# A change to a kernel

A Trainium2 kernel in raw Bass. Each change is traced through the code before it is run; then its result is given, and at the end why.

## The inputs

From the reference program:

~~~python
kernel_name = 'mk_adaln_d1_jaxref_r8_4c51af'
~~~

The reference program's inputs, by name, type and shape:

~~~text
L0_attn_x: float32 [1, 2048, 256]
L0_attn_in_proj_w: float32 [1160, 256]
L0_attn_conv_w: float32 [640, 4]
L0_attn_conv_b: float32 [640]
L0_attn_dt_bias: float32 [8]
L0_attn_A_log: float32 [8]
L0_attn_D: float32 [8]
L0_attn_norm_w: float32 [512]
L0_attn_out_proj_w: float32 [256, 512]
L0_ffn_router_w: float32 [256, 64]
L0_ffn_router_bias: float32 [64]
L0_ffn_wg: float32 [64, 256, 64]
L0_ffn_wu: float32 [64, 256, 64]
L0_ffn_wd: float32 [64, 64, 256]
L0_ffn_swg: float32 [2, 256, 256]
L0_ffn_swu: float32 [2, 256, 256]
L0_ffn_swd: float32 [2, 256, 256]
L0_c: float32 [1, 256]
L0_wmod: float32 [256, 1536]
~~~

## The kernel

This version passes the check below. Parts that the changes do not touch are left out, as marked.

~~~python
from contextlib import ExitStack
import concourse.bass as bass
from concourse import mybir
F32 = mybir.dt.float32
I32 = mybir.dt.int32
U32 = mybir.dt.uint32
ALU = mybir.AluOpType
ACT = mybir.ActivationFunctionType
AX = mybir.AxisListType
P = 128
S = 2048
H = 256
KH = H // P
EI = 512
KE = EI // P
NH, HP, N = 8, 64, 64
# ... lines 17 to 20 left out
G2 = 2
GT = G2 * P
GROUPS = S // GT
TILES = S // P
# ... lines 25 to 36 left out
    def __init__(self, sem, per, ahead=1):
        self.sem, self.per, self.ahead = sem, per, ahead
# ... lines 39 to 45 left out
def build(nc, x, w_in, conv, rows8, norm_w, w_out, w_router, rbias, w_gu, w_d, w_sgu, w_sd, cvec, w_mod, d_cols, out):
    with ExitStack() as ctx:
        def sb(name, shape, dt=F32):
            return ctx.enter_context(nc.sbuf_tensor(name, shape, dt))
        def sem(name):
            return ctx.enter_context(nc.semaphore(name))
        events = []
        def event(name, per, ahead=1):
            events.append(Event(sem(name), per, ahead))
            return events[-1]
        def dma_event(name, dmas=1):
            return Event(sem(name), 16 * dmas, ahead=0)
        expert_in = nc.dram_tensor("expert_in", (NE * REGION, H), F32).ap()
# ... lines 59 to 63 left out
        x_all = sb("x_all", [P, TILES, H])
# ... lines 65 to 72 left out
        run = sb("run", [P, NE])
# ... lines 74 to 116 left out
        r8 = part(2, NH)
# ... lines 118 to 121 left out
        before = part(P)
# ... lines 123 to 127 left out
        c_in = part(KH)
# ... lines 129 to 160 left out
        x1 = part(G2, H)
# ... lines 162 to 165 left out
        h2 = part(G2, H)
        h2T = part(KH, GT)
        h2s = part(G2, H)
# ... lines 169 to 184 left out
        wm = arena[:, mod_at:mod_at + KH * 6 * H].rearrange("p (k n) -> p k n", k=KH)
# ... lines 186 to 199 left out
        xsT = part(KH, QT * P)
        aT = part(QT * P, rows=FF)
        rows_at = top[0]
        xsb = [part(QT, H) for _ in range(2)]
        top[0] = rows_at
        pk_i = part(TILES * TOP, dt=I32)
        st_i = part(TILES * TOP, dt=I32)
        n_i = part(TILES * TOP, dt=I32)
        st_f = part(TILES * TOP)
        n_f = part(TILES * TOP)
        back = part(TILES * TOP)
        inlast = part(TILES * TOP)
        pos2 = part(TILES * TOP, dt=U32)
        top[0] = 0
        third = {"of": gu, "size": NE * KH * P}
        yg = [part(G2 * TOP, H, **third) for _ in range(2)]
# ... lines 216 to 221 stand in the diff
        s_csilu = sem("c_silu_ready")
        s_modp = sem("mod_in_psum")
# ... lines 224 to 230 stand in the diff
        rstd1_ready = event("rstd1_ready", 1)
        z1_ready = event("z1_ready", 2)
        z1T_done = event("z1T_done", 1)
        hT_ready = event("hT_ready", 2)
        convp_done = event("convp_done", 3)
        cin_ready = event("cin_ready", 3)
        dts_ready = event("dts_ready", 1)
        halo_saved = event("halo_saved", 1)
        tap_done = event("tap_done", CJ * (TAPS - 1))
        gatep_done = event("gatep_done", 2)
        xc_ready = event("xc_ready", 3)
        gs_ready = event("gs_ready", 2)
        dtx_ready = event("dtx_ready", 2)
        dte_ready = event("dte_ready", 2)
        dt_ready = event("dt_ready", 2)
        am_ready = event("am_ready", 2)
# ... lines 247 to 254 left out
        xdt_ready = event("xdt_ready", 2)
        xdd_ready = event("xdd_ready", 2)
        tap0_done = event("tap0_done", CJ)
        yd_done = event("yd_done", 2)
        yo_done = event("yo_done", 2)
        sn_done = event("sn_done", 2)
        smul_done = event("state_scaled", 2)
        state_ready = event("state_ready", 2)
        y1_done = event("y1_done", 2)
        y2_done = event("y2_done", 2)
        yf_done = event("yf_done", 2)
        ssq_ready = event("ssq_ready", 2)
        vy_ready = event("vy_ready", 1)
        rstdy_ready = event("rstdy_ready", 1)
        yT_done = event("yT_done", 2)
        yTs_ready = event("yTs_ready", 2)
# ... lines 271 to 276 stand in the diff
        rstd2_ready = event("rstd2_ready", 1)
        h2_step = event("h2_step", 4)
        h2_ready = event("h2_ready", 2)
        h2T_done = event("h2T_done", 1)
        h2T_ready = event("h2T_ready", 1)
        h2T_kept = event("h2T_kept", 1)
        lg_done = event("lg_done", 1)
        lgs_ready = event("lgs_ready", 1)
        lb_ready = event("lb_ready", 1)
        nm_ready = event("nm_ready", 1)
        el_ready = event("el_ready", 2)
        m8_ready = event("m8_ready", 2)
        ix_ready = event("ix_ready", 2)
        ixf_ready = event("ixf_ready", 1)
        oh_ready = event("oh_ready", 1)
        mask_ready = event("mask_ready", 1)
# ... lines 293 to 296 left out
        h2s_ready = event("h2_rows_copied", 1)
        run_ready = event("run_ready", 2)
        scattered = dma_event("scattered", G2 * TOP)
        rows_free = event("scattered_rows_free", 1)
# ... lines 301 to 305 left out
        s_fill = sem("padding_filled")
        s_wd = sem("down_loaded")
        s_wsh = sem("shared_loaded")
        s_zero = sem("zeros_ready")
# ... lines 310 to 336 left out
        def wait(eng, ev, g, k=None):
            count = ev.at(g, k)
            if not isinstance(count, int) or count > 0:
                eng.wait_ge(ev.sem, count)
        def wait_alone(eng, ev, g, k=None):
            eng.wait_ge(ev.sem, ev.at(g, k))
            eng.sem_inc(s_alone, 1)
        def staggered(eng, step):
            def at(i):
                step(*(g if 0 <= g < GROUPS else None for g in (i - 3, i - 2, i - 1, i, i + 1)))
            for i in range(-1, 3):
                at(i)
            with eng.Fori(3, GROUPS - 1) as i:
                step(i - 3, i - 2, i - 1, i, i + 1)
            for i in range(GROUPS - 1, GROUPS + 3):
                at(i)
        def tok(c):
            return slice(c * P, (c + 1) * P)
        @block.sync
# ... lines 356 to 372 stand in the diff
            with sp.Fori(0, GROUPS - 1) as g:
                wait(sp, scattered, g)
                sp.sem_inc(rows_free.sem, 1)
            L = GROUPS - 1
            wait(sp, gatep_done, L)
            wait(sp, halo_saved, L)
            wait(sp, xc_ready, L)
            sp.dma_start(wsh, w_sgu.rearrange("(k p) n -> p k n", p=P)).then_inc(s_wsh, 16)
            sp.dma_start(wsd, w_sd.rearrange("(k p) n -> p k n", p=P)).then_inc(s_wsh, 16)
            wait(sp, cw_steps, L)
            wait(sp, pos_ready, L)
            wait(sp, h2s_ready, L)
            wait(sp, run_ready, L)
            wait(sp, scattered, L)
            sp.dma_start(wd, w_d).then_inc(s_wd, 16)
            sp.wait_ge(s_tab, 1)
            def load(i, p):
                r = i * 2 + p
                rows = [sp.value_load(tab_i[0:1, bass.ds(r * QT + (XT + q), 1)], min_val=0, max_val=NE * REGION - P)
                        for q in range(2)]
                wait(sp, xsp_done, r - 2)
                for q in range(2):
                    sp.dma_start(xsb[p][:, q, :], expert_in[bass.ds(rows[q], P), :]).then_inc(xs_loaded[q][p].sem, 16)
            with sp.Fori(0, ROUNDS // 2) as i:
                for p in range(2):
                    load(i, p)
            with sp.Fori(0, GROUPS) as g:
                wait(sp, fin_ready, g)
                sp.dma_start(out[bass.ds(g * GT, GT), :].rearrange("(c p) d -> p c d", p=P), fin).then_inc(stored.sem, 16)
                wait(sp, stored, g)
                sp.sem_inc(fin_free.sem, 1)
        @block.gpsimd
        def _(pool):
# ... lines 406 to 409 left out
            pool_.memset(run[:], 0.0).then_inc(s_const, 1)
            pool_.memset(neg_half[:], -0.5).then_inc(s_const, 1)
            pool_.iota(iota_e[:], [[1, NE]], base=0, channel_multiplier=0,
                       allow_small_or_imprecise_dtypes=True).then_inc(s_const, 1)
            pool_.iota(iota8, [[0, 8], [1, NE]], base=0, channel_multiplier=0,
                       allow_small_or_imprecise_dtypes=True).then_inc(s_const, 1)
            pool.wait_ge(s_const, 6)
            pool_.affine_select(out=ident[:], in_=ident[:], compare_op=ALU.not_equal, fill=1.0, base=0,
                                pattern=[[-1, P]], channel_multiplier=1).then_inc(s_const, 1)
            pool_.affine_select(out=tri, in_=ones[:], compare_op=ALU.is_ge, fill=0.0, base=0,
                                pattern=[[1, P]], channel_multiplier=-1).then_inc(s_const, 1)
            pool_.affine_select(out=strict, in_=ones[:], compare_op=ALU.is_gt, fill=0.0, base=0,
                                pattern=[[-1, P]], channel_multiplier=1).then_inc(s_const, 1)
            pool_.affine_select(out=before, in_=ones[:], compare_op=ALU.is_gt, fill=0.0, base=0,
                                pattern=[[1, P]], channel_multiplier=-1).then_inc(s_const, 1)
# ... lines 425 to 434 stand in the diff
                pool_.tensor_tensor(rstd1, ve1, neg_half[:], ALU.pow).then_inc(rstd1_ready.sem, 1)
            def mix_inputs(g, c):
                wait(pool, dt_ready, g)
                if c:
                    wait(pool, seg_done, g, c)
                else:
                    wait(pool, seg_done, g - 1)
                pool_.tensor_tensor(am, bc(av[:, c, :], 2, P), bc(strict, 1, NH), ALU.mult).then_inc(am_ready.sem, 1)
            def mix_values(g, c):
                xs = xTs[:, c, :].rearrange("p (h d) -> p h d", d=HP)
                o = xdt[:, c, :].rearrange("p (h d) -> p h d", d=HP)
                wait(pool, xTs_ready, g, c + 1)
                wait(pool, yd_done, g - 1, c + 1)
                pool_.tensor_tensor(o, xs, bc(dt[:, c, :], 2, HP), ALU.mult).then_inc(xdt_ready.sem, 1)
                wait(pool, xdt_ready, g, c + 1)
# ... lines 450 to 454 left out
                wait(pool, y2_done, g, c + 1)
                wait(pool, gs_ready, g, c + 1)
                pool_.tensor_tensor(y[:, c, :], y[:, c, :], gs[:, c, :], ALU.mult).then_inc(yf_done.sem, 1)
            def rsqrt_rms(g):
                wait(pool, vy_ready, g)
                wait(pool, att_done, g - 1)
                pool_.tensor_tensor(rstdy, vy, neg_half[:], ALU.pow).then_inc(rstdy_ready.sem, 1)
            def rsqrt_route(g):
                wait(pool, ve2_ready, g)
                wait(pool, h2_step, g - 1)
                pool_.tensor_tensor(rstd2, ve2, neg_half[:], ALU.pow).then_inc(rstd2_ready.sem, 1)
            def count(g):
                wait(pool, rank_done, g)
                wait(pool, run_ready, g - 1)
                pool_.tensor_tensor(run[:], run[:], mask[:, 0, :], ALU.add).then_inc(run_ready.sem, 1)
# ... lines 470 to 475 stand in the diff
                    for k in range(TOP):
                        j = c * TOP + k
                        pool_.indirect_dma_start(expert_in, bass.IndirectOffsetOnAxis(ap=pos[:, j:j + 1], axis=0),
                                                 h2s[:, c, :], None).then_inc(scattered.sem, 16)
            def step(s, q, r, g, f):
                if g is not None:
                    mix_inputs(g, 0)
                    mix_inputs(g, 1)
                if s is not None:
                    count(s)
                if f is not None:
                    rsqrt_front(f)
                if r is not None:
                    rsqrt_rms(r)
                if g is not None:
                    mix_values(g, 0)
                    mix_values(g, 1)
                if s is not None:
                    scatter(s)
                if g is not None:
                    gate(g, 0)
                if r is not None:
                    rsqrt_route(r)
                if g is not None:
                    gate(g, 1)
            staggered(pool, step)
            pool.wait_ge(s_tab, 1)
            wait(pool, scattered, GROUPS - 1)
            def load(i, p):
                r = i * 2 + p
                rows = [pool.value_load(tab_i[0:1, bass.ds(r * QT + (XT + q), 1)], min_val=0, max_val=NE * REGION - P)
                        for q in (2, 3)]
                wait_alone(pool, xsp_done, r - 2)
                for q in (2, 3):
                    pool.dma_start(xsb[p][:, q, :], expert_in[bass.ds(rows[q - 2], P), :]).then_inc(xs_loaded[q][p].sem, 16)
            with pool.Fori(0, ROUNDS // 2) as i:
                for p in range(2):
                    load(i, p)
            pool.wait_ge(s_sel, 11)
            for p in range(2):
                wait(pool, ys_stored[p], ROUNDS // 2 - 1)
            for g in range(GROUPS):
                for c in range(G2):
                    for k in range(TOP):
                        j = c * TOP + k
                        at = (g * G2 + c) * TOP + k
                        if g >= 2:
                            wait(pool, comb_ready, g - 2, j + 1)
                        pool_.indirect_dma_start(yg[g % 2][:, j, :], None, expert_out[:, :],
                                                 bass.IndirectOffsetOnAxis(ap=pos2[:, at:at + 1], axis=0))\
                             .then_inc(gathered[j][g % 2].sem, 16)
        @block.scalar
# ... lines 528 to 537 stand in the diff
                for k in range(KH):
                    sc.activation(hT[:, k, :], B6[:, k * GT:(k + 1) * GT], ACT.Identity, bias=col1[:, k:k + 1],
                                  scale=col1[:, KH + k:KH + k + 1]).then_inc(hT_ready.sem, 1)
            def taps0(f, js):
                for j in js:
                    wait(a, cin_ready, f, j // 2 + 1)
                    wait(a, xc_ready, f - 1)
                    sc.activation(acc[:, j, :], cin[:, j, 0:GT], ACT.Identity, bias=cvw[:, j, TAPS:TAPS + 1],
                                  scale=cvw[:, j, 0:1]).then_inc(tap0_done.sem, 1)
            def front_conv_in(f):
                wait(a, halo_saved, f - 1)
                for n, b in enumerate((B7, B6)):
                    wait(a, convp_done, f, n + 1)
                    sc.activation(cin[:, 2 * n:2 * n + 2, TAPS - 1:], b[:, :].rearrange("p (j t) -> p j t", j=2),
                                  ACT.Copy).then_inc(cin_ready.sem, 1)
                    taps0(f, (2 * n, 2 * n + 1))
                wait(a, convp_done, f, 3)
                wait(a, dtx_ready, f - 1)
                sc.activation(cin[:, 4, TAPS - 1:], B7[:, 0:GT], ACT.Copy).then_inc(cin_ready.sem, 1)
                sc.activation(dts, B7[:, GT:GT + G2 * NH].rearrange("p (c h) -> p c h", c=G2), ACT.Copy)\
                  .then_inc(dts_ready.sem, 1)
                taps0(f, (4,))
            def front_silu(f):
# ... lines 561 to 564 left out
                sc.activation(xc, acc[:, 0:KE, :], ACT.Silu).then_inc(xc_ready.sem, 1)
                sc.activation(BT, acc[0:N, KE, :], ACT.Silu).then_inc(xc_ready.sem, 1)
                sc.activation(CT, acc[N:P, KE, :], ACT.Silu).then_inc(xc_ready.sem, 1)
                for c, b in enumerate((B6, B7)):
                    wait(a, gatep_done, f, c + 1)
                    wait(a, yf_done, f - 1, c + 1)
                    sc.activation(gs[:, c, :], b[:, :], ACT.Silu).then_inc(gs_ready.sem, 1)
            def front_exp(f):
                wait(a, dtx_ready, f)
                sc.activation(lnp, nab, ACT.Exp).then_inc(dte_ready.sem, 1)
            def front_ln(f):
                wait(a, dte_ready, f, 1)
                sc.activation(lnp, lnp, ACT.Ln, bias=1.0).then_inc(dte_ready.sem, 1)
            def mix_small(g, c):
# ... lines 579 to 582 left out
                sc.activation(ed[:, c, :], B2[:, 0:3 * NH], ACT.Exp).then_inc(gb_ready.sem, 1)
                wait(a, gm_ready, g - 1, c + 1)
                wait(a, sn_done, g - 1, c + 1)
                sc.activation(gb[:, c, :], B2[:, P:2 * P + N], ACT.Copy).then_inc(gb_ready.sem, 1)
            def mix_xT(g, c):
                wait(a, xT_done, g, c + 1)
                wait(a, xdt_ready, g - 1, c + 1)
                sc.activation(xTs[:, c, :], B3[:, :], ACT.Copy).then_inc(xTs_ready.sem, 1)
            def mix_E(g, c):
                wait(a, seg_done, g, c + 1)
                wait(a, yd_done, g - 1, c + 1)
                sc.activation(E[c], wide[:, :].rearrange("p (h l) -> p h l", l=P), ACT.Exp).then_inc(E_ready.sem, 1)
            def mix_square(g, c):
                wait(a, yf_done, g, c + 1)
                wait(a, vy_ready, g - 1)
                if c:
                    wait(a, ssq_ready, g, c)
                else:
                    wait(a, ssq_ready, g - 1)
                sc.activation(junk, y[:, c, :], ACT.Square, accum_out=ssq[:, c:c + 1]).then_inc(ssq_ready.sem, 1)
            def mix_yT(g, c):
                wait(a, yT_done, g, c + 1)
                wait(a, op_done, g - 1, c + 1)
                sc.activation(yT[:, c, :], B3[:, :], ACT.Copy).then_inc(yTs_ready.sem, 1)
            def route_h2T(g):
                wait(a, lg_done, g - 1)
                wait(a, h2T_kept, g - 1)
                wait(a, h2T_done, g)
                sc.activation(h2T, B3[:, :].rearrange("p (k t) -> p k t", k=KH), ACT.Copy).then_inc(h2T_ready.sem, 1)
# ... lines 612 to 617 stand in the diff
                for c in range(G2):
                    sc.activation(el[:, c, :], lgs[:, c, :], ACT.Exp, bias=nm[:, c:c + 1]).then_inc(el_ready.sem, 1)
            def step(s, q, r, g, f):
                if g is not None:
                    mix_small(g, 0)
                    mix_xT(g, 0)
                    mix_E(g, 0)
                if r is not None:
                    mix_yT(r, 0)
                if g is not None:
                    mix_small(g, 1)
                if q is not None:
                    route_h2T(q)
                if g is not None:
                    mix_xT(g, 1)
                    mix_E(g, 1)
                if f is not None:
                    front_hT(f)
                if r is not None:
                    mix_yT(r, 1)
# ... lines 638 to 645 stand in the diff
                if f is not None:
                    front_ln(f)
                    front_silu(f)
                if g is not None:
                    mix_square(g, 1)
            staggered(a, step)
            def shared(g):
                for j in range(KS):
                    wait(a, shp_done, g, j + 1)
                    wait(a, hid_ready, g - 1, j + 1)
                    sc.activation(shg[:, j, :], up_bank[j][:, 0:GT], ACT.Silu).then_inc(shg_ready.sem, 1)
            wait(a, halo_saved, GROUPS - 1)
            wait(a, gatep_done, GROUPS - 1)
            for g in range(EARLY):
                shared(g)
            wait(a, scattered, GROUPS - 1)
            def x_copy(r):
                wait(a, xsp_done, r)
                wait(a, gup_done, r - 1)
                sc.activation(xsT[:, 0, :], wide[:, 0:QT * P], ACT.Copy).then_inc(xsT_ready.sem, 1)
            def store(i, p):
                r = i * 2 + p
                wait(a, ys_ready, r)
                a.dma_start(expert_out[bass.ds(r * (QT * P), QT * P), :].rearrange("(q p) d -> p q d", p=P), ysb[p])\
                 .then_inc(ys_stored[p].sem, 16)
            def round_(i, p, more=True):
# ... lines 672 to 674 left out
                sc.activation(sg, B2[:, :].rearrange("p (q f) -> p q f", q=QT)[:, :, 0:FF], ACT.Silu).then_inc(sg_ready.sem, 1)
                if more:
                    x_copy(r + 1)
            def rows_out(i, p):
# ... lines 679 to 681 left out
                sc.activation(ysb[p][:, 0:2, :], B4[:, :].rearrange("p (q d) -> p q d", q=2), ACT.Copy).then_inc(ys_ready.sem, 1)
# ... lines 683 to 699 left out
            with a.Fori(EARLY, GROUPS) as g:
                shared(g)
        @block.tensor
        def _(pe):
# ... lines 704 to 706 left out
            for n in range(2 * KH):
                for k in range(KH):
                    mm = te.matmul(B2[:, n:n + 1], wm[:, k, n * P:(n + 1) * P], c_silu[:, k:k + 1],
                                   start=(k == 0), stop=(k == KH - 1))
            mm.then_inc(s_modp, 4)
            for n, b in ((2, B4), (3, B5), (4, B6), (5, B7)):
                for k in range(KH):
                    mm = te.matmul(b[:, 0:H], c_silu[:, k:k + 1].broadcast_to([P, P]), wm[:, k, n * H:(n + 1) * H],
# ... lines 715 to 740 left out
            def front_gate(f, c):
                wait(pe, cin_ready, f, 2 + c)
                if c:
                    wait(pe, dts_ready, f)
                for k in range(KH):
                    mm = te.matmul((B6, B7)[c][:, :], hT[:, k, tok(c)], wi[:, k, 0:EI], start=(k == 0), stop=(k == KH - 1))
                mm.then_inc(gatep_done.sem, 1)
# ... lines 748 to 758 left out
            def mix_xT(g, c, r=None, q=None):
                if not c:
                    wait(pe, state_ready, g - 1)
                elif q is not None:
                    wait(pe, h2T_ready, q)
                elif r is not None:
# ... lines 765 to 779 left out
            def mix_y(g, c, r=None, q=None):
                wait(pe, M_ready, g, c + 1)
                wait(pe, xdt_ready, g, c + 1)
                if c:
                    wait(pe, y2_done, g, c)
                    wait(pe, y1_done, g, c)
                else:
                    wait(pe, att_done, g - 1)
                for j in range(KE):
                    te.matmul(B4[:, j * P:(j + 1) * P], xc[:, j, tok(c)], diag_d[:, j, :], start=(j == 0), stop=False)
                for h in range(NH):
                    mm = te.matmul(B4[:, h * HP:(h + 1) * HP], E[c][:, h, :], xdt[:, c, h * HP:(h + 1) * HP],
                                   start=False, stop=(h == NH - 1))
                mm.then_inc(yd_done.sem, 1)
                if c:
                    wait(pe, state_ready, g, c)
                else:
                    wait(pe, state_ready, g - 1)
                    if q is not None:
                        wait(pe, lgs_ready, q)
                te.matmul(B5[:, :], CT[:, tok(c)], state, start=True, stop=True).then_inc(yo_done.sem, 1)
                wait(pe, xdd_ready, g, c + 1)
                if not c and r is not None:
                    wait(pe, yTs_ready, r)
                elif not c:
                    wait(pe, xTs_ready, g)
                te.matmul(B3[0:N, :], gb[:, c, P:P + N], xdd[:, c, :], start=True, stop=True).then_inc(sn_done.sem, 1)
            def mix_yT(r, c, g, q):
                wait(pe, yf_done, r, c + 1)
                if g is not None:
                    wait(pe, xTs_ready, g, c + 1)
                elif c:
                    wait(pe, h2T_ready, q)
                else:
                    wait(pe, state_ready, r)
                for j in range(KE):
                    mm = te.transpose(B3[:, j * P:(j + 1) * P], y[:, c, j * P:(j + 1) * P], ident[:])
                mm.then_inc(yT_done.sem, 1)
# ... lines 818 to 826 left out
            def route_turn(q, r):
                wait(pe, h2_ready, q)
                if r is not None:
                    wait(pe, yTs_ready, r, 1)
                for k in range(KH):
                    for c in range(G2):
                        mm = te.transpose(B3[:, k * GT + c * P:k * GT + (c + 1) * P], h2[:, c, k * P:(k + 1) * P], ident[:])
                mm.then_inc(h2T_done.sem, 1)
            def route_logits(q):
                wait(pe, h2T_ready, q)
                wait(pe, ohr_ready, q - 1)
                if isinstance(q, int):
                    wait(pe, y1_done, min(q + 1, GROUPS - 1))
# ... lines 840 to 856 left out
            def step(s, q, r, g, f):
                if g is not None:
                    mix_small(g, 0)
                    mix_xT(g, 0)
                    mix_seg(g, 0)
                if r is not None:
                    mix_yT(r, 0, g, q)
                if g is not None:
                    mix_small(g, 1)
                if q is not None:
                    route_turn(q, r)
                if r is not None:
                    mix_out(r, 0)
                if g is not None:
                    mix_xT(g, 1, r, q)
# ... lines 872 to 881 stand in the diff
                if f is not None:
                    front_conv(f)
                if g is not None:
# ... lines 885 to 894 stand in the diff
                    wait(pe, hid_ready, g - 1, j + 1)
                    for u in range(2):
                        for k in range(KH):
                            mm = te.matmul(up_bank[j][:, u * GT:(u + 1) * GT], wsh[:, k, u * SH + j * P:u * SH + (j + 1) * P],
                                           h2T_all[:, k, bass.ds(g * GT, GT)], start=(k == 0), stop=(k == KH - 1))
                    mm.then_inc(shp_done.sem, 1)
                wait(pe, hid_ready, g)
                for c in range(G2):
                    wait(pe, shx_ready, g - 1, c + 1)
                    for j in range(KS):
                        mm = te.matmul(wide[:, c * 512:c * 512 + H], hid[:, j, tok(c)], wsd[:, j, :],
                                       start=(j == 0), stop=(j == KS - 1))
                    mm.then_inc(shd_done.sem, 1)
            wait(pe, run_ready, GROUPS - 1)
            wait(pe, ohr_ready, GROUPS - 1)
            te.matmul(B5[:, 0:NE], ones[:], run[:], start=True, stop=True).then_inc(s_count, 1)
            wait(pe, h2T_kept, GROUPS - 1)
# ... lines 912 to 927 left out
            def expert_of(r):
                return [pe.value_load(tab_i[0:1, bass.ds(r * QT + q, 1)], min_val=0, max_val=(NE - 1) * H) for q in range(QT)]
            def up(r, offs):
                wait(pe, xsT_ready, r)
                wait(pe, act_ready, r - 1)
                for q in range(QT):
                    for k in range(KH):
                        mm = te.matmul(B2[:, q * P:(q + 1) * P], xsT[:, k, q * P:(q + 1) * P],
                                       gu[:, bass.ds(offs[q] + k * P, P)], start=(k == 0), stop=(k == KH - 1))
                mm.then_inc(gup_done.sem, 1)
            def down(r, offs):
                wait(pe, aT_ready, r)
                wait(pe, ys_ready, r - 1)
                for q in range(QT):
                    mm = te.matmul((B4, B5)[q // 2][:, (q % 2) * H:(q % 2 + 1) * H], aT[:, q * P:(q + 1) * P],
                                   wd[0:FF, bass.ds(offs[q], H)], start=True, stop=True)
# ... lines 944 to 984 left out
            with pe.Fori(EARLY, GROUPS) as g:
                shared(g)
        @block.vector
        def _(dve):
# ... lines 989 to 992 left out
            dve.wait_ge(s_csilu, 2)
            ve.tensor_scalar(neg_a, neg_a, -1.0, None, ALU.mult).then_inc(s_mod, 1)
            dve.wait_ge(s_modp, 8)
            ve.tensor_copy(col1[:, 0:KH], B2[:, 0:KH]).then_inc(s_mod, 1)
            ve.tensor_scalar(col1[:, KH:2 * KH], B2[:, KH:2 * KH], 1.0, None, ALU.add).then_inc(s_mod, 1)
            ve.tensor_copy(sb_row, B5[:, 0:H]).then_inc(s_mod, 1)
            ve.tensor_scalar(cb_row, B6[:, 0:H], 1.0, None, ALU.add).then_inc(s_mod, 1)
            for n, (b, row, tmp) in enumerate(((B4, ga_row, z1[:, 0, :]), (B7, gb_row[:], z1[:, 1, :]))):
                v = 2 + 4 * n
                ve.tensor_copy(tmp, b[:, 0:H]).then_inc(s_vec, 1)
                dve.wait_ge(s_vec, v + 1)
                ve.scalar_tensor_tensor(out=row, in0=tmp, scalar=-1.0, in1=tmp, op0=ALU.mult, op1=ALU.max).then_inc(s_vec, 1)
                dve.wait_ge(s_vec, v + 2)
                ve.tensor_scalar(row, row, 0.25, None, ALU.max).then_inc(s_vec, 1)
                ve.tensor_scalar(tmp, tmp, 0.0, 2.0, ALU.is_ge, ALU.mult).then_inc(s_vec, 1)
# ... lines 1008 to 1014 stand in the diff
            for j in range(KE):
                ve.tensor_scalar(diag_d[:, j, :], ident[:], dcol[:, j:j + 1], None, ALU.mult).then_inc(s_mod, 1)
# ... lines 1017 to 1022 stand in the diff
                    wait_alone(dve, stats1, f, c + 1)
                    ve.bn_aggr(mv1[:, c, :], st6[:, c, :]).then_inc(mv1_ready.sem, 1)
                wait(dve, mv1_ready, f)
                wait(dve, rstd1_ready, f - 1)
                ve.tensor_scalar(ve1, mv1[:, :, 1], LN_EPS, None, ALU.add).then_inc(ve1_ready.sem, 1)
            def front_z(f):
                wait(dve, rstd1_ready, f)
                wait(dve, z1T_done, f - 1)
                for c in range(G2):
                    ve.tensor_scalar(z1[:, c, :], x_all[:, f * G2 + c, :], mv1[:, c, 0:1], rstd1[:, c:c + 1],
                                     ALU.subtract, ALU.mult).then_inc(z1_ready.sem, 1)
            def front_conv(f, js):
                for k in range(1, TAPS):
                    for n, j in enumerate(js):
                        if k == 1:
# ... lines 1038 to 1046 left out
            def front_dtx(f):
                wait(dve, dts_ready, f)
                wait(dve, dt_ready, f - 1)
                ve.tensor_tensor(dtx, dts, bc(r8[:, 0, :], 1, G2), ALU.add).then_inc(dtx_ready.sem, 1)
# ... lines 1051 to 1068 left out
            def mix_y(g, c):
                heads = lambda ap: ap.rearrange("p (h d) -> p h d", d=HP)
                wait(dve, yo_done, g, c + 1)
                wait(dve, yT_done, g - 1, c + 1)
                wait(dve, ssq_ready, g - 1, c + 1)
                ve.tensor_tensor(heads(y[:, c, :]), heads(B5[:, :]), bc(ed[:, c, 0:NH], 2, HP), ALU.mult)\
                  .then_inc(y1_done.sem, 1)
                ve.tensor_tensor(heads(state), heads(state), bc(ed[0:N, c, 2 * NH:], 2, HP), ALU.mult)\
                  .then_inc(smul_done.sem, 1)
                wait(dve, y1_done, g, c + 1)
                ve.tensor_tensor(y[:, c, :], y[:, c, :], B4[:, :], ALU.add).then_inc(y2_done.sem, 1)
                wait(dve, smul_done, g, c + 1)
                wait(dve, sn_done, g, c + 1)
                ve.tensor_tensor(state, state, B3[0:N, :], ALU.add).then_inc(state_ready.sem, 1)
            def mix_rms(g):
                wait(dve, ssq_ready, g)
                wait(dve, rstdy_ready, g - 1)
                ve.tensor_scalar(vy, ssq, 1.0 / EI, RMS_EPS, ALU.mult, ALU.add).then_inc(vy_ready.sem, 1)
            def mix_residual(g, c):
# ... lines 1088 to 1093 stand in the diff
                ve.tensor_tensor(x1[:, c, :], x1[:, c, :], x_all[:, g * G2 + c, :], ALU.add).then_inc(x1_ready.sem, 1)
            def route_stats(g):
# ... lines 1096 to 1102 stand in the diff
                wait(dve, mv2_ready, g)
                wait(dve, rstd2_ready, g - 1)
                ve.tensor_scalar(ve2, mv2[:, :, 1], LN_EPS, None, ALU.add).then_inc(ve2_ready.sem, 1)
            def route_norm(g):
                wait(dve, rstd2_ready, g)
                wait(dve, h2T_done, g - 1)
                wait(dve, h2s_ready, g - 1)
                for c in range(G2):
                    ve.tensor_scalar(h2[:, c, :], x1[:, c, :], mv2[:, c, 0:1], rstd2[:, c:c + 1],
                                     ALU.subtract, ALU.mult).then_inc(h2_step.sem, 1)
                for c in range(G2):
                    wait(dve, h2_step, g, c + 1)
                    ve.tensor_tensor(h2[:, c, :], h2[:, c, :], cb_row, ALU.mult).then_inc(h2_step.sem, 1)
                for c in range(G2):
                    wait(dve, h2_step, g, c + 3)
                    ve.tensor_tensor(h2[:, c, :], h2[:, c, :], sb_row, ALU.add).then_inc(h2_ready.sem, 1)
            def route(g):
# ... lines 1120 to 1136 left out
                ve.tensor_copy(idx_all[:, bass.ds(g * (G2 * TOP), G2 * TOP)], ixf)
# ... lines 1138 to 1140 left out
            def weigh(g):
# ... lines 1142 to 1147 left out
                wait(dve, cw_steps, g, 2)
                ve.tensor_reduce(csum, four(cw), AX.X, ALU.add).then_inc(cw_steps.sem, 1)
                wait(dve, cw_steps, g, 3)
                ve.reciprocal(rcs, csum).then_inc(cw_steps.sem, 1)
                wait(dve, cw_steps, g, 4)
                ve.tensor_tensor(four(cw_all[:, bass.ds(g * (G2 * TOP), G2 * TOP)]), four(cw), bc(rcs, 2, TOP), ALU.mult)\
                  .then_inc(cw_steps.sem, 1)
            def send(q):
                o4 = lambda ap: ap.rearrange("p (c k) e -> p c k e", c=G2)
                wait(dve, rank_done, q)
                ve.tensor_tensor(o4(ohr), o4(oh), bc(B5[:, 0:G2 * NE].rearrange("p (c e) -> p c e", c=G2), 2, TOP), ALU.mult)\
                  .then_inc(ohr_ready.sem, 1)
                wait(dve, ohr_ready, q)
                ve.tensor_reduce(rank, ohr, AX.X, ALU.add).then_inc(rank_ready.sem, 1)
                wait(dve, rank_ready, q)
                wait(dve, rows_free, q - 1)
# ... lines 1164 to 1171 stand in the diff
                if r is not None:
                    mix_rms(r)
                if q is not None:
                    route_norm(q)
                if g is not None:
                    mix_M(g, 0)
                if r is not None:
                    mix_residual(r, 0)
                if f is not None:
                    front_z(f)
                if g is not None:
                    mix_M(g, 1)
                if r is not None:
                    mix_residual(r, 1)
                if q is not None:
# ... lines 1187 to 1196 stand in the diff
                    front_dtx(f)
                    front_conv(f, (4,))
                    front_halo(f)
                if g is not None:
                    mix_y(g, 1)
                if f is not None:
                    front_dt(f)
                if q is not None:
                    send(q)
            staggered(dve, step)
            dve.wait_ge(s_count, 1)
            plan = [0]
            def planned(ins):
                plan[0] += 1
                ins.then_inc(s_plan, 1)
                dve.wait_ge(s_plan, plan[0])
# ... lines 1213 to 1233 left out
            ve.tensor_scalar(tab[:, 1:2], tab[:, 10:11], tab[:, 3:4], None, ALU.mult).then_inc(s_cols, 1)
            def shared_hidden(g):
                for j in range(KS):
                    wait(dve, shg_ready, g, j + 1)
                    wait(dve, shd_done, g - 1)
                    ve.tensor_tensor(hid[:, j, :], shg[:, j, :], up_bank[j][:, GT:], ALU.mult).then_inc(hid_ready.sem, 1)
            def shared_sum(g):
                for c in range(G2):
                    wait(dve, shd_done, g, c + 1)
                    wait(dve, base_ready, g - 1)
                    ve.tensor_tensor(sh_x[:, c, :], wide[:, c * 512:c * 512 + H], gb_row[:], ALU.mult)\
                      .then_inc(shx_ready.sem, 1)
                for c in range(G2):
                    wait(dve, shx_ready, g, c + 1)
                    ve.tensor_tensor(x_all[:, g * G2 + c, :], sh_x[:, c, :], x_all[:, g * G2 + c, :], ALU.add)\
                      .then_inc(base_ready.sem, 1)
# ... lines 1250 to 1255 stand in the diff
            for g in range(1, EARLY):
                shared_hidden(g)
                shared_sum(g)
            wait(dve, scattered, GROUPS - 1)
            def x_copy(r):
                wait(dve, xsp_done, r)
                wait(dve, gup_done, r - 1)
                ve.tensor_copy(xsT[:, 1, :], wide[:, QT * P:]).then_inc(xsT_ready.sem, 1)
            def choose(r, p):
                wait(dve, sel_steps, r - 1)
                ve.tensor_tensor(selw[0], bc(iota_e[:], 1, 2), bc(idx_all[:, bass.ds(r * 2, 2)], 2, NE), ALU.is_equal)\
                  .then_inc(sel_steps.sem, 1)
            def chosen(r, k):
                wait(dve, sel_steps, r, k)
                if k == 1:
                    ve.tensor_tensor(selw[1], selw[0], bc(pack[:], 1, 2), ALU.mult).then_inc(sel_steps.sem, 1)
                else:
                    ve.tensor_reduce(pk_all[:, bass.ds(r * 2, 2)], selw[1], AX.X, ALU.add).then_inc(sel_steps.sem, 1)
# ... lines 1274 to 1330 left out
            def gather(i, p):
                g = i * 2 + p
                for c in range(G2):
                    for k in range(TOP):
                        j = c * TOP + k
                        wait(dve, gathered[j][p], i)
                        if k:
                            wait(dve, comb_ready, g, j)
                            ve.scalar_tensor_tensor(out=comb[:, c, :], in0=yg[p][:, j, :],
                                                    scalar=cw_all[:, bass.ds(g * (G2 * TOP) + j, 1)],
                                                    in1=comb[:, c, :], op0=ALU.mult, op1=ALU.add).then_inc(comb_ready.sem, 1)
                        else:
                            wait(dve, fin_steps, g - 1)
                            ve.tensor_scalar(comb[:, c, :], yg[p][:, j, :], cw_all[:, bass.ds(g * (G2 * TOP) + j, 1)], None,
# ... lines 1345 to 1349 left out
                for c in range(G2):
                    wait(dve, fin_steps, g, c + 1)
                    ve.tensor_tensor(fin[:, c, :], fin[:, c, :], x_all[:, g * G2 + c, :], ALU.add).then_inc(fin_ready.sem, 1)
            with dve.Fori(EARLY // 2, GROUPS // 2) as i:
# ... lines 1354 to 1357 left out
            for i in range((GROUPS - EARLY) // 2, GROUPS // 2):
                for p in range(2):
                    gather(i, p)
def kernel(L0_attn_x, L0_attn_in_proj_w, L0_attn_conv_w, L0_attn_conv_b, L0_attn_dt_bias, L0_attn_A_log, L0_attn_D,
# ... lines 1362 to 1374 left out
    data = {
# ... lines 1376 to 1378 left out
        "rows8": np.stack([rows(v) for v in (L0_attn_dt_bias, L0_attn_A_log)], axis=1),
# ... lines 1380 to 1387 left out
        "cvec": columns(arr(L0_c)[0]),
        "w_mod": arr(L0_wmod),
# ... lines 1390 to 1397 left out
~~~

## The check

Each version is built for the chip and then run in the instruction-level simulator with its race detector on. The run must end, and the outputs must be finite and agree with the reference within bounds. A version can fail by a data race, a semaphore race, a deadlock, NaN or inf, wrong values, a read of memory that it has not written, or a refusal by the build. The simulator fills memory that was never written with NaN and refuses most reads of bytes that still belong to an earlier tile. The race detector takes semaphore waits and drains, with what follows from them, as order. Queue order serves between TensorE's matmuls and transposes, except in the row-tile case below; on another engine it does not order a compute instruction's write after an earlier compute instruction's read, whatever the distance. It also counts as data races, when nothing orders them, two engines on one PSUM bank and 32-partition quadrant, reads included; two matmuls from different row tiles of one tiling mode into one bank and quadrant; and two Pool instructions in which different Q7 cores both read or both write the same 16 partitions, the cores being counted from each operand's start partition. A wait on an engine's compute instruction covers its earlier compute instructions. Most reads of SBUF or PSUM bytes last written under another tensor's name are refused, padding included.

## Change 1, to the kernel above

~~~diff
--- before.py
+++ after.py
@@ -216,6 +216,7 @@
         comb = part(G2, H, **third)
         fin = part(G2, H, **third)
         s_x = sem("x_loaded")
+        s_c = sem("condition_loaded")
         s_w = sem("weights_loaded")
         s_const = sem("constants_made")
         s_vec = sem("vector_setup")
@@ -224,7 +225,7 @@
         s_mod = sem("mod_ready")
         s_gu = sem("gate_up_loaded")
         s_alone = sem("wait_alone")
-        NW = 12
+        NW = 7
         stats1 = event("stats1", 2)
         mv1_ready = event("mv1_ready", 2)
         ve1_ready = event("ve1_ready", 1)
@@ -271,6 +272,7 @@
         op_done = event("op_done", 2)
         att_done = event("att_done", 2)
         x1_ready = event("x1_ready", 2)
+        x1_kept = event("x1_kept", 1)
         stats2 = event("stats2", 2)
         mv2_ready = event("mv2_ready", 2)
         ve2_ready = event("ve2_ready", 1)
@@ -356,17 +358,19 @@
         def _(sp):
             for ev in events:
                 sp.sem_inc(ev.sem, ev.per * ev.ahead)
-            sp.dma_start(x_all[:], x.rearrange("(t p) d -> p t d", p=P)).then_inc(s_x, 16)
-            sp.dma_start(c_in, cvec).then_inc(s_w, 16)
-            sp.dma_start(wm, w_mod.rearrange("(k p) n -> p k n", p=P)).then_inc(s_w, 16)
+            x_tiles = x.rearrange("(t p) d -> p t d", p=P)
+            sp.dma_start(c_in, cvec).then_inc(s_c, 16)
+            sp.dma_start(r8, rows8).then_inc(s_c, 16)
+            sp.dma_start(wm, w_mod.rearrange("(k p) n -> p k n", p=P)).then_inc(s_c, 16)
+            sp.dma_start(x_all[:, 0:G2, :], x_tiles[:, 0:G2, :]).then_inc(s_x, 16)
             sp.dma_start(wi, w_in.rearrange("(k p) n -> p k n", p=P)).then_inc(s_w, 16)
             sp.dma_start(cvw, conv).then_inc(s_w, 16)
-            sp.dma_start(r8, rows8).then_inc(s_w, 16)
             sp.dma_start(nw, norm_w).then_inc(s_w, 16)
             sp.dma_start(wo, w_out.rearrange("(k p) n -> p k n", p=P)).then_inc(s_w, 16)
             sp.dma_start(wr, w_router.rearrange("(k p) n -> p k n", p=P)).then_inc(s_w, 16)
             sp.dma_start(rb, rbias).then_inc(s_w, 16)
             sp.dma_start(dcol, d_cols).then_inc(s_w, 16)
+            sp.dma_start(x_all[:, G2:, :], x_tiles[:, G2:, :]).then_inc(s_x, 16)
             sp.wait_ge(s_zero, 1)
             sp.dma_start(expert_in.rearrange("(e r) d -> r e d", e=NE)[0:P, :, :], bc(zeros[:], 1, NE)).then_inc(s_fill, 16)
             sp.dma_start(gu[:], w_gu).then_inc(s_gu, 16)
@@ -425,10 +429,8 @@
             pool_.iota(pidx[:], [[0, 1]], base=0, channel_multiplier=1,
                        allow_small_or_imprecise_dtypes=True).then_inc(s_const, 1)
             pool.wait_ge(s_const, 11)
-            pool.wait_ge(s_w, 16 * (NW - 2))
             pool.wait_ge(s_modp, 8)
             pool.wait_ge(s_mod, 3)
-            pool.wait_ge(s_fill, 16)
             def rsqrt_front(f):
                 wait(pool, ve1_ready, f)
                 wait(pool, z1_ready, f - 1)
@@ -470,6 +472,8 @@
                 wait(pool, run_ready, g, 1)
                 pool_.tensor_tensor(run[:], run[:], mask[:, 1, :], ALU.add).then_inc(run_ready.sem, 1)
             def scatter(g):
+                if isinstance(g, int) and g == 0:
+                    pool.wait_ge(s_fill, 16)
                 wait_alone(pool, pos_ready, g)
                 wait_alone(pool, h2s_ready, g)
                 for c in range(G2):
@@ -528,10 +532,11 @@
         def _(act_e):
             a = act_e
             sc = nc.scalar
-            a.wait_ge(s_w, 16 * (NW - 2))
+            a.wait_ge(s_c, 48)
             sc.activation(c_silu, c_in, ACT.Silu).then_inc(s_csilu, 1)
             sc.activation(neg_a, r8[:, 1, :], ACT.Exp).then_inc(s_csilu, 1)
             a.wait_ge(s_vec, 2)
+            a.wait_ge(s_w, 16 * NW)
             def front_hT(f):
                 wait(a, z1T_done, f)
                 wait(a, gatep_done, f - 1)
@@ -612,6 +617,13 @@
             def keep_h2T(g):
                 wait(a, h2T_ready, g)
                 sc.activation(h2T_all[:, :, bass.ds(g * GT, GT)], h2T, ACT.Copy).then_inc(h2T_kept.sem, 1)
+            def keep_x1(g):
+                wait(a, x1_ready, g)
+                sc.activation(x_all[:, bass.ds(g * G2, G2), :], x1, ACT.Copy).then_inc(x1_kept.sem, 1)
+            def copy_rows(q):
+                wait(a, h2_ready, q)
+                wait(a, rows_free, q - 1)
+                sc.activation(h2s, h2, ACT.Copy).then_inc(h2s_ready.sem, 1)
             def route_exp(g):
                 wait(a, nm_ready, g)
                 wait(a, cw_steps, g - 1)
@@ -638,8 +650,13 @@
                 if q is not None:
                     route_exp(q)
                     keep_h2T(q)
+                if r is not None:
+                    keep_x1(r)
                 if f is not None:
                     front_conv_in(f)
+                if q is not None:
+                    copy_rows(q)
+                if f is not None:
                     front_exp(f)
                 if g is not None:
                     mix_square(g, 0)
@@ -872,10 +889,11 @@
                     mix_seg(g, 1)
                 if f is not None:
                     front_zT(f)
+                if r is not None:
+                    mix_yT(r, 1, g, q)
                 if q is not None:
                     route_logits(q)
                 if r is not None:
-                    mix_yT(r, 1, g, q)
                     mix_out(r, 1)
                 if g is not None:
                     mix_y(g, 0, r, q)
@@ -885,10 +903,9 @@
                     mix_y(g, 1)
                 if f is not None:
                     front_gate(f, 0)
+                    front_gate(f, 1)
                 if q is not None:
                     send(q, g)
-                if f is not None:
-                    front_gate(f, 1)
             staggered(pe, step)
             def shared(g):
                 for j in range(KS):
@@ -1008,7 +1025,7 @@
                 dve.wait_ge(s_vec, v + 4)
                 ins = ve.scalar_tensor_tensor(out=row, in0=tmp, scalar=-1.0, in1=row, op0=ALU.add, op1=ALU.mult)
                 ins.then_inc(s_mod, 1)
-            dve.wait_ge(s_w, 16 * (NW - 2))
+            dve.wait_ge(s_w, 16 * NW)
             for j in range(KE):
                 ve.tensor_scalar(wo[:, j, :], wo[:, j, :], nw[:, j:j + 1], None, ALU.mult).then_inc(s_mod, 1)
             dve.wait_ge(s_const, 11)
@@ -1017,6 +1034,8 @@
             dve.wait_ge(s_mod, 15)
             dve.wait_ge(s_x, 16)
             def front_stats(f):
+                if isinstance(f, int) and f == 1:
+                    dve.wait_ge(s_x, 32)
                 for c in range(G2):
                     ve.bn_stats(st6[:, c, :], x_all[:, f * G2 + c, :]).then_inc(stats1.sem, 1)
                 for c in range(G2):
@@ -1088,6 +1107,7 @@
                 wait(dve, op_done, g, c + 1)
                 wait(dve, rstdy_ready, g)
                 wait(dve, h2_step, g - 1)
+                wait(dve, x1_kept, g - 1)
                 ve.scalar_tensor_tensor(out=x1[:, c, :], in0=B4[:, 0:H], scalar=rstdy[:, c:c + 1], in1=ga_row,
                                         op0=ALU.mult, op1=ALU.mult).then_inc(att_done.sem, 1)
                 wait(dve, att_done, g, c + 1)
@@ -1096,7 +1116,6 @@
                 for c in range(G2):
                     wait(dve, x1_ready, g, c + 1)
                     ve.bn_stats(st6b[:, c, :], x1[:, c, :]).then_inc(stats2.sem, 1)
-                    ve.tensor_copy(x_all[:, g * G2 + c, :], x1[:, c, :])
                 for c in range(G2):
                     wait_alone(dve, stats2, g, c + 1)
                     ve.bn_aggr(mv2[:, c, :], st6b[:, c, :]).then_inc(mv2_ready.sem, 1)
@@ -1164,8 +1183,6 @@
                 ve.scalar_tensor_tensor(out=pos, in0=ixf, scalar=float(REGION), in1=rank, op0=ALU.mult, op1=ALU.add)\
                   .then_inc(pos_ready.sem, 1)
                 ve.tensor_copy(rank_all[:, bass.ds(q * (G2 * TOP), G2 * TOP)], rank)
-                wait(dve, h2_ready, q)
-                ve.tensor_copy(h2s, h2).then_inc(h2s_ready.sem, 1)
             def step(s, q, r, g, f):
                 if f is not None:
                     front_stats(f)
@@ -1187,10 +1204,10 @@
                     route(q)
                 if r is not None:
                     route_stats(r)
+                if g is not None:
+                    mix_y(g, 0)
                 if q is not None:
                     weigh(q)
-                if g is not None:
-                    mix_y(g, 0)
                 if f is not None:
                     front_conv(f, (0, 1))
                     front_conv(f, (2, 3))
@@ -1250,6 +1267,7 @@
             wait(dve, xc_ready, GROUPS - 1)
             wait(dve, gatep_done, GROUPS - 1)
             shared_hidden(0)
+            wait(dve, x1_kept, GROUPS - 1)
             shared_sum(0)
             dve.wait_ge(s_tabp, 1)
             ve.tensor_copy(tab_i[0:1, :], B5[0:1, 0:2 * XT]).then_inc(s_tab, 1)
~~~

### Trace

1. Hunks in order.
 - New semaphore `s_c`; `NW` 12 to 7; new event `x1_kept` (per 1, ahead 1).
 - SP: `c_in`, `r8`, `wm` move to `s_c`. The `x_all` load becomes two DMAs, tiles 0:2 and 2:16, both on `s_x`.
 - Pool setup loses the waits on `s_w` and `s_fill`; `scatter` gains a conditional `s_fill` wait.
 - ACT setup waits `s_c` 48, and later `s_w` 112.
 - ACT gains `keep_x1` (x1 to `x_all`) and `copy_rows` (h2 to h2s), both called in `step`.
 - PE: `mix_yT(r, 1)` moves before `route_logits`; `front_gate(f, 1)` moves before `send`. Banks B3, B5, B7.
 - DVE: `s_w` 112; `s_x` 32 at f == 1; wait on `x1_kept` in `mix_residual`; the copies to `x_all` and `h2s` are removed; `mix_y(g, 0)` goes before `weigh`; `x1_kept` is waited before `shared_sum(0)`.

2. Weight counts. The old list on `s_w` holds ten DMAs: c_in, wm, wi, cvw, r8, nw, wo, wr, rb, dcol, so `16 * (NW - 2)` was 160. The new list is wi, cvw, nw, wo, wr, rb, dcol: seven, 112 = `16 * NW`. `s_c` has three, 48. Each of these waits asks for the full total of its semaphore, so no partial mix can meet it. The constant 12 in the version before, which the change replaces by 7, was harmless.

3. Who needs the moved loads? ACT reads `c_in` and `r8` after `s_c` 48. DVE waits `s_csilu` 2, which follows that wait, before `neg_a` and later `r8[:, 0, :]`. PE reads `wm` together with `c_silu`. Its opening lines 704 to 706 are left out, but any wait on `s_csilu` there inherits `s_c` 48. `wi` is first read in the front matmuls, after ACT's `hT_ready`, which follows `s_w` 112. The printed Pool bodies read no weights. Nothing printed fails here.

4. The split load of x. SP issues `sp.dma_start(x_all[:, 0:G2, :], ...).then_inc(s_x, 16)`, then seven weight DMAs, then `sp.dma_start(x_all[:, G2:, :], ...).then_inc(s_x, 16)`. No SP wait stands between them; the first SP wait is `sp.wait_ge(s_zero, 1)`, after both. So both DMAs can be in flight, and `s_x` can receive 16 from either.
 DVE then runs `dve.wait_ge(s_x, 16)` and calls `front_stats(0)`, which reads `x_all` tiles 0 and 1. Does 16 mean that the first DMA landed? The Trainium skill's DMA page says that a DMA's 16 are separate +1 writes from engines that finish independently, and that a threshold shared by two DMAs in flight can be met by the later one's completions. With, say, 12 increments from the first and 4 from the second, the wait passes while tiles 0 and 1 are incomplete.

5. Could another wait close step 4? DVE's earlier `s_w` 112 proves that the seven weight DMAs between them landed. Those use a different semaphore. The same page says that issue order on a queue is not completion order, and that an increment follows earlier writes of its own SDMA engine only. Both x loads have 128 partitions outermost and so spread over all 16 engines, and engine 3's +1 from the second load can stand in for engine 9's missing one from the first. The seven weight completions do cover earlier writes on engines they used, which makes stale data less likely, but the first load's increments and the second's remain unordered with respect to this wait. The wait at 16 can be met by different increments. Before the change `s_x` had a single DMA, so 16 was its full total. This is a semaphore race.

6. The second wait, `if isinstance(f, int) and f == 1: dve.wait_ge(s_x, 32)`. `staggered` calls `at(i)` for i = -1, 0, 1, 2 with Python integers, and f = i + 1. At i = 0, f is the integer 1, so the wait is emitted, and 32 is the full total. Tiles 2 to 15 are covered from there on.

7. The same idiom in `scatter`: `if isinstance(g, int) and g == 0: pool.wait_ge(s_fill, 16)`. Its argument is s = i - 3. GROUPS = 2048 / 256 = 8. The static calls with i = -1 to 2 give s = -4 to -1, so None. Group 0 comes in `eng.Fori(3, GROUPS - 1)` at i = 3, where the argument is the loop expression `i - 3`, not an int. The static tail, i = 7 to 10, gives s = 4 to 7. The wait is therefore never emitted.
 The fill writes rows 0 to 127 of each expert's region in `expert_in`; the scatters write rows `ixf * REGION + rank`, small ranks included. No printed line orders the fill before the scatters: SP waits neither on `s_fill` nor on anything derived from it. This is a second fault, a DRAM write against a write, reached only when group 0 is scattered.

8. `keep_x1`. It waits `x1_ready` of g, which `mix_residual` increments after reading `x_all[:, g*2+c]`, so the overwrite follows the read. Next group, `wait(dve, x1_kept, g - 1)` stands before x1 is rewritten. `wait(dve, x1_kept, GROUPS - 1)` stands before `shared_sum(0)` reads and rewrites `x_all`. The early SP `sem_inc(ev.sem, ev.per * ev.ahead)` provides the count for g - 1 = -1. Closed.

9. `copy_rows`. ACT waits `h2_ready` of q and `rows_free` of q - 1; the latter comes from SP after `scattered` of q - 1, which Pool issues in this same step as scatter(s). Before that Pool needs `xTs_ready` of g, given by ACT earlier in its step, and `pos_ready` of s, from DVE's previous step. No cycle appears. `route_norm` of the next group waits `h2s_ready`, so h2 is not overwritten too soon, and `scatter` waits `h2s_ready` too. The ACT operands are fp32 SBUF of equal shapes.

10. PE moves. `mix_yT(r, 1)` writes B3 after `xTs_ready` (g, 2); on ACT that copy comes after `route_h2T(q)`, so the h2T contents of B3 have been read. When g is None the wait on `h2T_ready` does the same. `front_gate(f, 1)` waits `cin_ready` 3 and `dts_ready`, the readers of B7; `send` uses B5. On ACT, `front_conv_in` is behind `route_exp(q)`, which needs DVE's `route(q)` and PE's earlier `route_logits`: no cycle. DVE's `mix_y(g, 0)` before `weigh` needs PE's mix_y, whose waits on DVE in the printed lines are for earlier DVE work only.

11. Weighing. The spots in steps 4 and 7 are both unordered on the printed code. The `s_x` wait is met first, before the first `front_stats`, and on its face is a wait that different increments can meet. The missing fill wait comes some steps later and would be a data race on `expert_in`. The forecast is a semaphore race on `s_x`, with the data race as the alternative if the two loads' increments were accepted as ordered.

Verdict before the run: it fails with a semaphore race (chance of passing: 5 in 100).

### Result

The version failed with a data race.

~~~text
RaceCondition: Single-core race (core 0)
WRITE(expert_in) without proper synchronization with prior op WRITE(expert_in) that updates padding_filled to 16, but this WRITE only waited on padding_filled >= 0. Both are SDMA packets (numbered per (queue, engine) ring, over the whole run, in the order their producers registered them): prior is packets on HWDGE queue of SP (qSPDynamicHW) engines 0,1,2,3,4,5,6,7,8,9,10,11,12,13,14,15 (#12 on engine 0); current is packet #0 on SWDGE queue 0 (qPoolDynamic) engine 0: different DMA queues, and nothing but a waited semaphore orders packets across queues. Remedy: wait the earlier DMA's semaphore b [cut]
Prior Instruction I-159 :  SP DMACopy wait:S[zeros_ready]>=1 out=[dt.float32@expert_in_set:[[256, 128], [557056, 64], [1, 256]]] in=[dt.float32@zeros_set:[[256, 128], [0, 64], [1, 256]]] queue=qSPDynamicHW mode=Copy oob_is_err=True cce_op=AluOpType.bypass single_packet=False ant_dge_precooked=True  update:S[padding_filled]+=16
Current Instruction I-516 :  PL DMACopy out=[dt.float32@expert_in_set:[[256, 139264], [1, 256]]] in=[dt.float32@arena_set+23008:[[25900, 128], [1, 256]], dt.uint32@arena_set+25630:[[25900, 128], [1, 1]], R[Pool_last_index_514]] queue=qPoolDynamic mode=Copy oob_is_err=True cce_op=AluOpType.bypass single_packet=False ant_dge_precooked=False  update:S[scattered]+=16
~~~

## Trying a fix

Step 7 found this fault. The prior write is SP's fill, I-159, raising `padding_filled` (`s_fill`) to 16; the current one is Pool's scatter I-516, whose wait counts as 0. The message is cut after its remedy. The scatter needs an unconditional wait, legal inside `Fori`. Step 4's shared `s_x` is mended too.

~~~diff
--- before.py
+++ after.py
@@ -218,4 +218,5 @@
         s_x = sem("x_loaded")
         s_c = sem("condition_loaded")
+        s_xr = sem("x_rest_loaded")
         s_w = sem("weights_loaded")
         s_const = sem("constants_made")
@@ -371,5 +372,5 @@
             sp.dma_start(rb, rbias).then_inc(s_w, 16)
             sp.dma_start(dcol, d_cols).then_inc(s_w, 16)
-            sp.dma_start(x_all[:, G2:, :], x_tiles[:, G2:, :]).then_inc(s_x, 16)
+            sp.dma_start(x_all[:, G2:, :], x_tiles[:, G2:, :]).then_inc(s_xr, 16)
             sp.wait_ge(s_zero, 1)
             sp.dma_start(expert_in.rearrange("(e r) d -> r e d", e=NE)[0:P, :, :], bc(zeros[:], 1, NE)).then_inc(s_fill, 16)
@@ -473,6 +474,5 @@
                 pool_.tensor_tensor(run[:], run[:], mask[:, 1, :], ALU.add).then_inc(run_ready.sem, 1)
             def scatter(g):
-                if isinstance(g, int) and g == 0:
-                    pool.wait_ge(s_fill, 16)
+                pool.wait_ge(s_fill, 16)
                 wait_alone(pool, pos_ready, g)
                 wait_alone(pool, h2s_ready, g)
@@ -1036,5 +1036,5 @@
             def front_stats(f):
                 if isinstance(f, int) and f == 1:
-                    dve.wait_ge(s_x, 32)
+                    dve.wait_ge(s_xr, 16)
                 for c in range(G2):
                     ve.bn_stats(st6[:, c, :], x_all[:, f * G2 + c, :]).then_inc(stats1.sem, 1)
~~~

Every scatter, the one for group 0 in the loop included, now follows a wait for the fill's full 16. The fill depends on `s_zero`, not on a scatter, so no cycle arises, and repeated waits stay satisfied. Each x load has its own full total of 16, and the static call at f == 1 still emits its wait. Remaining risks are one more semaphore and a fault in the reordered PE, ACT or DVE work that the first stop hid. Chance of passing: 80 in 100.

The patched version passed the check.

The run confirms that the unconditional wait cures the reported race; the patched version was not run on a chip. It keeps the overlap of the fill with the setup and the early steps, and repeats in later groups a wait already met. "Step 4's shared `s_x` is mended too" names no fault: the full wait on `s_w` already covered the first x load. No run tested the split into `s_xr` alone. The message is cut inside its remedy, not after it.

## Why change 1 failed

Before the change, the unconditional `pool.wait_ge(s_fill, 16)` in the Pool setup stood ahead of every scatter. The Trainium skill's DMA page gives the rule: only a waited completion semaphore at its full count orders DMAs on different queues.

On a chip the zero fill could therefore land over scattered rows. How often is not run.

The trace in hindsight. Step 7 had the real cause, with the right arithmetic. Steps 4 and 5 went wrong in holding that the `s_x` wait can pass while tiles 0 and 1 are incomplete, and step 11 in calling that spot unordered and ranking it above step 7. Step 5 called the weight completions only "less likely" protection.

DVE executes `dve.wait_ge(s_w, 16 * NW)` before `dve.wait_ge(s_x, 16)`. The full 112 includes `wi`, loaded after the first x DMA on the same SP queue with 128 partitions outermost, hence on all 16 engines. By the DMA page's rule that step 5 itself quotes, each engine's increment lands only after every earlier write from that engine. So the first load's data and increments are in before DVE looks at `s_x`.

The patched version gives the second load its own semaphore, so its pass does not test the shared one. The failing run reported only the fill against the scatter, and step 5 could have been closed by that rule, leaving step 7 as the forecast.

To carry over. When a wait is moved under a Python test on a loop index, list which calls pass an int: group 0 here was reached only inside `Fori`. Before calling a semaphore shared by two DMAs racy, check whether an earlier full wait on a DMA issued between them already covers the first one on every engine.
